# A change to a kernel

A Trainium2 kernel in raw Bass. Each change is traced through the code before it is run; then its result is given, and at the end why.

## The inputs

The reference program's inputs, by name, type and shape:

~~~text
L0_attn_x: float32 [2, 1024, 128]
L0_attn_Wq: float32 [128, 128]
L0_attn_bq: float32 [128]
L0_attn_Wk: float32 [128, 128]
L0_attn_bk: float32 [128]
L0_attn_Wv: float32 [128, 128]
L0_attn_bv: float32 [128]
L0_attn_Wa: float32 [16, 128]
L0_attn_ba: float32 [16]
L0_attn_Wb: float32 [16, 128]
L0_attn_bb: float32 [16]
L0_attn_conv_q: float32 [128, 1, 4]
L0_attn_conv_k: float32 [128, 1, 4]
L0_attn_conv_v: float32 [128, 1, 4]
L0_attn_Wo: float32 [128, 128]
L0_attn_bo: float32 [128]
L0_ffn_w_gate: float32 [352, 128]
L0_ffn_w_up: float32 [352, 128]
L0_ffn_w_down: float32 [128, 352]
L1_attn_Wqkv: float32 [128, 384]
L1_attn_bqkv: float32 [384]
L1_attn_Wproj: float32 [128, 128]
L1_attn_bproj: float32 [128]
L1_ffn_gate_w: float32 [128, 8]
L1_ffn_sh_gate: float32 [128, 256]
L1_ffn_sh_up: float32 [128, 256]
L1_ffn_sh_down: float32 [256, 128]
L1_ffn_rt_gate: float32 [8, 128, 256]
L1_ffn_rt_up: float32 [8, 128, 256]
L1_ffn_rt_down: float32 [8, 256, 128]
~~~

## The kernel

This version passes the check below. Parts that the changes do not touch are left out, as marked.

~~~python
import concourse.bass as bass
from concourse import mybir
from contextlib import ExitStack
F32 = mybir.dt.float32
BF16 = mybir.dt.bfloat16
I32 = mybir.dt.int32
ALU = mybir.AluOpType
ACT = mybir.ActivationFunctionType
AX = mybir.AxisListType
BATCH, SEQ, D = 2, 1024, 128
TOKENS = BATCH * SEQ
P = 128
TILES = TOKENS // P
# ... lines 14 to 30 left out
class Kernel:
    def __init__(self, nc, ctx):
        self.nc, self.ctx, self.stage = nc, ctx, 0
        self.x = self.sb("residual", [P, TILES, D])
        self.ident = self.sb("ident", [P, P])
# ... lines 36 to 40 left out
    def sb(self, name, shape, dt=F32, ctx=None):
        return (ctx or self.ctx).enter_context(self.nc.sbuf_tensor(name, shape, dt))
# ... lines 43 to 49 left out
    def in_stage(self, stage, *args):
        self.stage_sems = []
        stage(self, *args)
        self.nc.clear_and_free_semaphores(self.stage_sems)
        self.nc.all_engine_barrier()
        self.stage_sems = None
LN_STEPS = 7
class Norm:
    def __init__(self, k, tag, ctx, xn=None):
# ... lines 59 to 65 left out
        self.xn = xn if xn is not None else k.sb(f"xn{tag}", [P, TILES, D], ctx=ctx)
# ... lines 67 to 70 left out
    def on_vector_stats(self, ch):
# ... lines 72 to 81 left out
        nc.vector.tensor_scalar(self.var[:, :], tmp[:, 4, :], 1.0 / D, LN_EPS, ALU.mult, ALU.add).then_inc(self.s_var, 1)
# ... lines 83 to 88 left out
    def on_vector_apply(self, dve):
        dve.wait_ge(self.s_rstd, 1)
        for t in range(TILES):
            self.nc.vector.tensor_scalar(self.xn[:, t, :], self.k.x[:, t, :], self.mean[:, t:t + 1],
                                         self.rstd[:, t:t + 1], ALU.subtract, ALU.mult).then_inc(self.s_xn, 1)
class Quant:
# ... lines 95 to 99 left out
        self.xs = k.sb(f"q_xs{tag}", [P, width], ctx=ctx)
# ... lines 101 to 107 left out
    def on_vector(self, ch, src, slot, s_y):
        nc, xs, magic = self.nc, self.xs[:, :], self.magic[:, slot, :]
# ... lines 110 to 121 left out
def prepare(k, x_in, w_gate, w_up, w_down):
    nc = k.nc
    with ExitStack() as ctx:
# ... lines 125 to 132 left out
        with nc.Block() as block:
            @block.sync
            def _(sp):
                sp.dma_start(raw[:, 6 * D:], w_down).then_inc(s_w, 16)
                for m, w in enumerate((w_gate, w_up)):
                    sp.dma_start(raw[:, (3 * m) * D:(3 * m + 2) * D].rearrange("p (t c) -> p t c", t=2),
                                 w[0:2 * P, :].rearrange("(t p) c -> p t c", p=P)).then_inc(s_w, 16)
                    sp.dma_start(raw[0:FF - 2 * P, (3 * m + 2) * D:(3 * m + 3) * D], w[2 * P:FF, :]).then_inc(s_w, 16)
                sp.dma_start(k.x[:, :, :], x_in.rearrange("b (t p) c -> p (b t) c", p=P)).then_inc(s_x, 16)
                sp.wait_ge(s_x, 16)
            @block.gpsimd
            def _(pool):
                nc.gpsimd.memset(k.ident[:, :], 0.0).then_inc(k.s_ident, 1)
                pool.wait_ge(k.s_ident, 1)
                nc.gpsimd.affine_select(out=k.ident[:, :], in_=k.ident[:, :], compare_op=ALU.not_equal, fill=1.0,
                                        base=0, pattern=[[-1, P]], channel_multiplier=1).then_inc(k.s_ident, 1)
                pool.wait_ge(s_dve, Quant.STEPS + 1)
                q.on_gpsimd_round(0).then_inc(s_round, 1)
                pool.wait_ge(s_round, 1)
                q.on_gpsimd_scale(quantised[:, :], 0).then_inc(s_wq, 1)
            @block.vector
            def _(dve):
                ch = Chain(dve, s_dve)
                for m in range(2):
                    ins = nc.vector.memset(raw[FF - 2 * P:P, (3 * m + 2) * D:(3 * m + 3) * D], 0.0)
                ch.link(ins)
                dve.wait_ge(s_w, 5 * 16)
                q.on_vector(ch, raw[:, :], 0, s_y)
            @block.tensor
            def _(pe):
                pe.wait_ge(k.s_ident, 2)
                pe.wait_ge(s_wq, 1)
                for m in range(2):
                    for t, (o, n) in enumerate(KT):
                        nc.tensor.transpose(tp[:, m, o:o + n], quantised[0:n, (3 * m + t) * D:(3 * m + t + 1) * D],
                                            k.ident[0:n, 0:n])
                for t, (o, n) in enumerate(KT):
                    ins = nc.tensor.transpose(tp[0:n, 2, t * D:(t + 1) * D], quantised[:, 6 * D + o:6 * D + o + n],
                                              k.ident[:, :])
                ins.then_inc(s_tp, 1)
            @block.scalar
            def _(act):
                act.wait_ge(s_tp, 1)
                for m in range(2):
                    nc.scalar.copy(k.gu_wT[:, m * FF:(m + 1) * FF], tp[:, m, 0:FF])
                nc.scalar.copy(k.down_wT[:, 0:2, :].rearrange("p t c -> p (t c)"), tp[:, 2, 0:2 * D])
                nc.scalar.copy(k.down_wT[0:KT[2][1], 2, :], tp[0:KT[2][1], 2, 2 * D:3 * D])
def fp4_ffn(k, tag):
# ... lines 181 to 183 left out
    with ExitStack() as ctx:
# ... lines 185 to 194 left out
                def _(dve):
                    ch = Chain(dve, s_dve)
                    ln.on_vector_stats(ch)
                    ln.on_vector_apply(dve)
                    for h in range(2):
                        dve.wait_ge(ln.s_xn, (h + 1) * HALF)
                        q.on_vector(ch, ln.xn[:, h * HALF:(h + 1) * HALF, :].rearrange("p t c -> p (t c)"), h, None)
                    assert ch.n == LN_STEPS + 2 * Quant.STEPS
                @block.gpsimd
                def _(pool):
                    ln.on_gpsimd(pool)
                    for h in range(2):
                        pool.wait_ge(s_dve, LN_STEPS + (h + 1) * Quant.STEPS)
                        q.on_gpsimd_round(h).then_inc(s_round, 1)
                        pool.wait_ge(s_round, h + 1)
                        q.on_gpsimd_scale(xq[:, h * HALF:(h + 1) * HALF, :].rearrange("p t c -> p (t c)"), h).then_inc(s_xq, 1)
                @block.tensor
                def _(pe):
                    for h in range(2):
                        pe.wait_ge(s_xq, h + 1)
                        for t in range(h * HALF, (h + 1) * HALF):
                            ins = nc.tensor.transpose(tp[:, t // 4, (t % 4) * P:(t % 4 + 1) * P], xq[:, t, :], k.ident[:, :])
                            if t % 4 == 3:
                                ins.then_inc(s_tp, 1)
                @block.scalar
                def _(act):
                    for g in range(4):
                        act.wait_ge(s_tp, g + 1)
                        nc.scalar.copy(xqT[:, g * 4 * P:(g + 1) * 4 * P], tp[:, g, :])
        with ExitStack() as inner:
# ... lines 225 to 234 left out
            s_gu, s_silu, s_h, s_dve, s_round, s_hq, s_tp, s_hqT, s_yd, s_res = (k.sem(f"{n}{tag}") for n in names)
            PER = Quant.STEPS + 1
            with nc.Block() as block:
                @block.tensor
                def _(pe):
# ... lines 240 to 257 left out
                    for j in range(PAIRS):
# ... lines 259 to 264 left out
                        if j >= 1:
                            pe.wait_ge(s_res, j)
                        project()
                @block.scalar
                def _(act):
                    for j in range(PAIRS):
                        act.wait_ge(s_gu, j + 1)
                        if j >= 1:
                            act.wait_ge(s_h, j)
                        nc.scalar.activation(silu[:, :, :], gu[:, :, 0, 0:FF], ACT.Silu).then_inc(s_silu, 1)
                        act.wait_ge(s_tp, j + 1)
                        if j >= 1:
                            act.wait_ge(s_yd, j)
                        nc.scalar.copy(hqT[:, :, 0:2, :].rearrange("p s t c -> p s (t c)"), tp[:, :, 0:2 * P])
                        nc.scalar.copy(hqT[0:KT[2][1], :, 2, :], tp[0:KT[2][1], :, 2 * P:3 * P]).then_inc(s_hqT, 1)
                @block.vector
                def _(dve):
                    ch = Chain(dve, s_dve)
                    def residual(j):
                        dve.wait_ge(s_yd, j + 1)
                        xs = k.x[:, 2 * j:2 * j + 2, :].rearrange("p t c -> p (t c)")
                        nc.vector.scalar_tensor_tensor(xs, y[:, 0:2 * D], 0.5, xs, ALU.mult, ALU.add).then_inc(s_res, 1)
                    for j in range(PAIRS):
                        dve.wait_ge(s_silu, j + 1)
                        nc.vector.tensor_tensor(h[:, :, :], silu[:, :, :], gu[:, :, 1, 0:FF], ALU.mult).then_inc(s_h, 1)
# ... lines 290 to 297 left out
                def _(pool):
                    for j in range(PAIRS):
                        pool.wait_ge(s_dve, (j + 1) * Quant.STEPS)
                        q.on_gpsimd_round(j % 2).then_inc(s_round, 1)
                        pool.wait_ge(s_round, j + 1)
                        if j >= 1:
                            pool.wait_ge(s_tp, j)
                        q.on_gpsimd_scale(hq[:, :, :].rearrange("p s c -> p (s c)"), j % 2).then_inc(s_hq, 1)
# ... lines 306 to 310 left out
        def _(sp):
            sp.dma_start(out.rearrange("b (t p) c -> p (b t) c", p=P), k.x[:, :, :]).then_inc(s_out, 16)
            sp.wait_ge(s_out, 16)
HEADS = 16
DH = D // HEADS
# ... lines 316 to 319 left out
BANK = 512
NORM_EPS = 1e-6
def transposed_norm(k, tag, xnT, xn=None):
# ... lines 323 to 329 left out
            def _(dve):
                ln.on_vector_stats(Chain(dve, s_dve))
                ln.on_vector_apply(dve)
            @block.gpsimd
            def _(pool):
                ln.on_gpsimd(pool)
            @block.tensor
            def _(pe):
                for t in range(TILES):
                    pe.wait_ge(ln.s_xn, t + 1)
                    ins = nc.tensor.transpose(tp[:, t // 4, (t % 4) * P:(t % 4 + 1) * P], ln.xn[:, t, :], k.ident[:, :])
                    if t % 4 == 3:
                        ins.then_inc(s_tp, 1)
            @block.scalar
            def _(act):
                for g in range(4):
                    act.wait_ge(s_tp, g + 1)
                    nc.scalar.copy(xnT[:, g * 4 * P:(g + 1) * 4 * P], tp[:, g, :])
def delta_constants(k, ctx):
# ... lines 349 to 355 left out
    with nc.Block() as block:
        @block.gpsimd
        def _(pool):
            nc.gpsimd.memset(k.ones[:, :], 1.0).then_inc(s_m, 1)
            nc.gpsimd.memset(k.place[:, :, :], 0.0).then_inc(s_m, 1)
            pool.wait_ge(s_m, 2)
            m3 = lambda t: t[:, :].rearrange("p (h d) -> p h d", d=DH)
            nc.gpsimd.affine_select(out=m3(k.same_head), in_=m3(k.ones), compare_op=ALU.is_ge, fill=0.0, base=0,
                                    pattern=[[-DH, HEADS], [0, DH]], channel_multiplier=1).then_inc(s_m, 1)
            pool.wait_ge(s_m, 3)
            nc.gpsimd.affine_select(out=m3(k.same_head), in_=m3(k.same_head), compare_op=ALU.is_ge, fill=0.0,
                                    base=DH - 1, pattern=[[DH, HEADS], [0, DH]], channel_multiplier=-1).then_inc(s_m, 1)
        @block.vector
        def _(dve):
            dve.wait_ge(k.s_ident, 2)
            dve.wait_ge(s_m, 4)
            nc.vector.tensor_reduce(k.channel[:, :], k.ident[:, :].rearrange("p (h e) -> p e h", e=DH), AX.X,
                                    ALU.add).then_inc(s_v, 1)
            dve.wait_ge(s_v, 1)
            for e in range(DH):
                nc.vector.tensor_scalar(k.pick[:, e, :], k.same_head[:, :], k.channel[:, e:e + 1], None, ALU.mult)
                col = lambda t: t.rearrange("p (h d) -> p h d", d=DH)[:, :, e]
                nc.vector.tensor_copy(col(k.place[:, e, :]), col(k.same_head[:, :]))
# ... lines 379 to 421 left out
def delta_inputs(k, ctx, xnT, wT, gT, gwide, bias, taps, qT, kT, decay, nab, bv):
# ... lines 423 to 426 left out
    with ExitStack() as inner:
# ... lines 428 to 438 left out
        s_sel, s_inv, s_back = k.sem("s_sel"), k.sem("s_inv"), k.sem("s_back")
# ... lines 440 to 442 left out
        with nc.Block() as block:
            @block.gpsimd
            def _(pool):
                nc.gpsimd.memset(pad[:, :, :, 0:LEAD], 0.0)
                nc.gpsimd.memset(pad[:, :, :, LEAD + SEQ:PAD], 0.0).then_inc(s_pad, 1)
                nc.gpsimd.tensor_copy(from_row[:, :, :], k.ident[0:NN, 0:NN].unsqueeze(2).to_broadcast([NN, NN, P]))
                nc.gpsimd.memset(to_row[:, :, :], 0.0).then_inc(s_sel, 1)
                pool.wait_ge(s_sel, 1)
                nc.gpsimd.memset(to_row[:, :, :].rearrange("p a b -> p (a b)")[:, ::NN + 1], 1.0).then_inc(s_sel, 1)
                for m in range(2):
                    nc.gpsimd.tensor_copy(gwide[:, m, :].rearrange("p (h d) -> p h d", d=DH),
                                          gT[:, m, :].unsqueeze(2).to_broadcast([P, HEADS, DH])).then_inc(s_g, 1)
            @block.tensor
            def _(pe):
# ... lines 457 to 478 left out
                for n in range(NN):
                    if n >= 4:
                        pe.wait_ge(s_fin, n - 3)
                    nc.tensor.matmul(ps2[:, n % 4, :], from_row[:, n, :], norm[:, 1, :],
                                     start=True, stop=True).then_inc(s_back, 1)
# ... lines 484 to 507 left out
            def _(dve):
# ... lines 509 to 529 left out
                for n in range(NN):
                    m, c = n // NB, n % NB
                    dve.wait_ge(s_back, n + 1)
                    at = slice(c * BANK, (c + 1) * BANK)
                    nc.vector.tensor_tensor((qT, kT)[m][:, at], act_out[:, m, at], ps2[:, n % 4, :],
                                            ALU.mult).then_inc(s_fin, 1)
# ... lines 536 to 550 left out
            def _(pe):
                for n in range(NB * DH):
                    c, e = n // DH, n % DH
                    if n >= 8:
                        pe.wait_ge(s_ev[n % 2], (n - 8) // 2 + 1)
                    nc.tensor.matmul(ps[:, n % 8, :], k.pick[:, e, :], kT[:, c * BANK:(c + 1) * BANK],
                                     start=True, stop=True).then_inc(s_mm, 1)
            @block.scalar
            def _(act):
                for n in range(0, NB * DH, 2):
                    act.wait_ge(s_mm, n + 1)
                    nc.scalar.copy(target(n), source(n)).then_inc(s_ev[0], 1)
            @block.vector
            def _(dve):
                for n in range(1, NB * DH, 2):
                    dve.wait_ge(s_mm, n + 1)
                    nc.vector.tensor_copy(target(n), source(n)).then_inc(s_ev[1], 1)
def delta_scan(k, hist, decay, nab, bv, v3):
    nc = k.nc
    WIDE = NC * DH
    with ExitStack() as ctx:
# ... lines 572 to 581 left out
        spread = lambda ap: ap.unsqueeze(2).to_broadcast([P, NC, DH])
        def at(ap, t):
            return v3(ap)[:, :, t]
        def before(kind, t):
            return start[:, kind, :] if t == 0 else hist[:, kind, t - 1, :]
        with nc.Block() as block:
            @block.gpsimd
            def _(pool):
                nc.gpsimd.memset(start[:, 0, :], 0.0).then_inc(s_init, 1)
                nc.gpsimd.tensor_copy(by_chunk(start[:, 1, :]), k.channel[:, :].unsqueeze(1).to_broadcast([P, NC, DH])
                                      ).then_inc(s_init, 1)
                pool.wait_ge(s_init, 2)
                for t in range(CHUNK):
                    wait(pool, s_state1, t)
                    nc.gpsimd.tensor_tensor(by_chunk(decayed[:, 1, :]), by_chunk(before(1, t)), spread(at(decay[:, :], t)),
                                            ALU.mult).then_inc(s_dec1, 1)
                    wait(pool, s_state0, t)
                    nc.gpsimd.tensor_tensor(by_chunk(decayed[:, 0, :]), by_chunk(before(0, t)), spread(at(decay[:, :], t)),
                                            ALU.mult).then_inc(s_dec0, 1)
                    pool.wait_ge(s_wt1, t + 1)
                    nc.gpsimd.tensor_tensor(by_chunk(outer[:, 1, :]), spread(wt[:, 1, :]), by_chunk(hist[:, 0, t, :]),
                                            ALU.mult).then_inc(s_outer1, 1)
# ... lines 604 to 607 left out
            def _(dve):
                dve.wait_ge(s_init, 2)
                for t in range(CHUNK):
                    key = hist[:, 0, t, :]
                    wait(dve, s_state0, t)
                    nc.vector.tensor_tensor(prod[:, 0, :], before(0, t), key, ALU.mult).then_inc(s_prod, 1)
                    wait(dve, s_state1, t)
                    nc.vector.tensor_tensor(prod[:, 1, :], before(1, t), key, ALU.mult).then_inc(s_prod, 1)
# ... lines 616 to 618 left out
                    nc.vector.tensor_tensor(wt[:, 1, :], sk[:, 1, :], at(nab[:, :], t), ALU.mult).then_inc(s_wt1, 1)
                    nc.vector.tensor_reduce(sk[:, 0, :], by_chunk(prod[:, 0, :]), AX.X, ALU.add).then_inc(s_sk, 1)
                    dve.wait_ge(s_sk, 2 * t + 2)
                    nc.vector.tensor_tensor(wt[:, 0, :], sk[:, 0, :], at(nab[:, :], t), ALU.mult).then_inc(s_wt0, 1)
# ... lines 623 to 625 left out
                    nc.vector.tensor_tensor(by_chunk(outer[:, 0, :]), spread(wt[:, 0, :]), by_chunk(key),
                                            ALU.mult).then_inc(s_outer0, 1)
# ... lines 628 to 631 left out
def delta_starts(k, hist, qT, z):
    nc = k.nc
    LAST = CHUNK - 1
    with ExitStack() as ctx:
# ... lines 636 to 640 left out
        s_fin, s_chain, s_R, s_T, s_S, s_z, s_zero = (
            k.sem(n) for n in ("s_fin2", "s_chain", "s_R", "s_T", "s_S", "s_z", "s_Rzero"))
        s_fin = [s_fin, k.sem("s_fin3")]
        ends = hist[:, :, LAST, :].rearrange("p k (b n e) -> p k b n e", b=BATCH, e=DH)
        def spread(kind, c):
            return (fin[:, kind, c % 4].rearrange("p b (h e) -> p b h e", e=DH),
                    ends[:, kind, :, c, :].unsqueeze(2).to_broadcast([P, BATCH, HEADS, DH]))
        with nc.Block() as block:
            @block.gpsimd
            def _(pool):
                nc.gpsimd.memset(R[:, 0, :, :], 0.0).then_inc(s_R, BATCH)
                for c in range(CHUNKS - 1):
                    if c >= 4:
                        pool.wait_ge(s_chain, BATCH * (c - 3))
                    nc.gpsimd.tensor_copy(*spread(0, c)).then_inc(s_fin[0], 1)
            @block.tensor
            def _(pe):
                def wide(kind, c, b):
                    return fin[:, kind, c % 4, b, :]
                def z_of(c):
# ... lines 661 to 664 left out
                    ins.then_inc(s_z, 1)
                for c in range(CHUNKS):
# ... lines 667 to 669 left out
                    for b in range(BATCH):
                        pe.wait_ge(s_R, BATCH * c + b + 1)
                        if c < CHUNKS - 1:
                            nc.tensor.matmul(psR[:, b, 0:P], wide(0, c, b), k.ident[:, :], start=True, stop=False)
                            nc.tensor.matmul(psR[:, b, 0:P], wide(1, c, b), R[:, c % 2, b, :],
# ... lines 675 to 677 left out
                    for b in range(BATCH):
                        ins = nc.tensor.transpose(psS[:, c % 2, b, :], R[:, c % 2, b, :], k.ident[:, :])
# ... lines 680 to 684 left out
            def _(dve):
                def weigh_own(t):
                    st = hist[:, 0, t, :].rearrange("p (n e) -> p n e", e=DH)
                    qv = qT[:, :].rearrange("p (n t) -> p n t", t=CHUNK)[:, :, t].unsqueeze(2).to_broadcast([P, NC, DH])
                    nc.vector.tensor_tensor(st, st, qv, ALU.mult)
                for c in range(CHUNKS - 1):
                    for b in range(BATCH):
# ... lines 692 to 694 left out
                        nc.vector.tensor_tensor(R[:, (c + 1) % 2, b, :], psR[:, b, 0:P], k.same_head[:, :],
                                                ALU.mult).then_inc(s_R, 1)
# ... lines 697 to 700 left out
            def _(act):
# ... lines 702 to 707 left out
                for c in range(CHUNKS):
# ... lines 709 to 711 left out
                    if c >= 2:
                        act.wait_ge(s_z, c - 1)
                    nc.scalar.copy(S[:, c % 2], psS[:, c % 2, 0:BATCH]).then_inc(s_S, 1)
def delta_out(k, hist, z, v3, oT, woT, bo):
    nc = k.nc
    NB = TOKENS // BANK
    PERB = BANK // CHUNK
    PER_TILE = BANK // P
    with ExitStack() as ctx:
        ps = k.ps("out_ps", [P, NB, BANK], ctx=ctx)
        s_weighed, s_ready, s_o, s_copied, s_y = (k.sem(n) for n in ("s_weighed", "s_ready", "s_o", "s_ocopied", "s_y"))
        rows = hist[:, :, :, :].rearrange("p k t (n e) -> p k n t e", e=DH)
        with nc.Block() as block:
            @block.tensor
            def _(pe):
                def sums(kind, c, start, stop):
                    for e in range(DH):
                        ins = nc.tensor.matmul(ps[:, c, :], k.place[:, e, :], rows[:, kind, c * PERB:(c + 1) * PERB, :, e],
# ... lines 730 to 752 left out
            def _(dve):
                for c in range(NB):
                    at = slice(c * PERB, (c + 1) * PERB)
                    own, other = (hist[:, kind, :, :].rearrange("p t (n e) -> p t n e", e=DH)[:, :, at, :] for kind in range(2))
                    zv = v3(z[:, :])[:, at, :].rearrange("p n t -> p t n").unsqueeze(3).to_broadcast([P, CHUNK, PERB, DH])
                    nc.vector.tensor_tensor(other, other, zv, ALU.mult).then_inc(s_weighed, 1)
# ... lines 759 to 761 left out
                for c in range(NB):
                    dve.wait_ge(s_y, c + 1)
                    xs = k.x[:, PER_TILE * c:PER_TILE * (c + 1), :].rearrange("p t c -> p (t c)")
                    nc.vector.tensor_tensor(xs, xs, z[:, c * BANK:(c + 1) * BANK], ALU.add)
            @block.scalar
            def _(act):
                for c in range(NB):
                    act.wait_ge(s_o, c + 1)
                    nc.scalar.copy(oT[:, c * BANK:(c + 1) * BANK], ps[:, c, :]).then_inc(s_copied, 1)
EXPERTS = 8
# ... lines 772 to 777 stand in the diff
        self.shared_gu = k.sb("m_shared_gu", [P, 2, INNER], ctx=ctx)
        self.shared_down = k.sb("m_shared_down", [P, HALVES, D], ctx=ctx)
        self.gu = k.sb("m_gu", [P, EXPERTS, 2 * INNER], ctx=ctx)
        self.down = k.sb("m_down", [P, EXPERTS, HALVES * D], ctx=ctx)
        self.before = k.sb("m_before", [P, P], ctx=ctx)
        self.ones = k.sb("m_ones", [P, P], ctx=ctx)
# ... lines 784 to 789 stand in the diff
        nc = k.nc
        with nc.Block() as block:
            @block.sync
            def _(sp):
                sp.dma_start(self.router[:, :], w["gate_w"]).then_inc(self.s_w, 16)
                sp.dma_start(self.shared_gu[:, 0, :], w["sh_gate"]).then_inc(self.s_w, 16)
                sp.dma_start(self.shared_gu[:, 1, :], w["sh_up"]).then_inc(self.s_w, 16)
                sp.dma_start(self.shared_down[:, :, :], w["sh_down"].rearrange("(t p) c -> p t c", p=P)).then_inc(self.s_w, 16)
                for m, name in enumerate(("rt_gate", "rt_up")):
                    sp.dma_start(self.gu[:, :, m * INNER:(m + 1) * INNER], w[name].rearrange("e p i -> p e i")).then_inc(self.s_w, 16)
                sp.dma_start(self.down[:, :, :].rearrange("p e (t c) -> p e t c", c=D),
                             w["rt_down"].rearrange("e (t p) c -> p e t c", p=P)).then_inc(self.s_w, 16)
            @block.gpsimd
            def _(pool):
                nc.gpsimd.memset(self.ones[:, :], 1.0).then_inc(self.s_c, 1)
                pool.wait_ge(self.s_c, 1)
                nc.gpsimd.affine_select(out=self.before[:, :], in_=self.ones[:, :], compare_op=ALU.is_gt, fill=0.0,
                                        base=0, pattern=[[1, P]], channel_multiplier=-1)
# ... lines 808 to 813 stand in the diff
        where = k.sb(f"where{tag}", [P, TILES], I32, ctx=ctx)
        which = k.sb(f"which{tag}", [P, SLOTS], I32, ctx=ctx)
        s_scattered = k.sem(f"s_scattered{tag}")
# ... lines 817 to 827 stand in the diff
    with ExitStack() as ctx:
        f = lambda name, shape: k.sb(f"{name}{tag}", shape, ctx=ctx)
        logits = k.ps(f"logits{tag}", [P, BANK], ctx=ctx)
        counts = k.ps(f"counts{tag}", [P, 2, BANK], ctx=ctx)
        top, score, first = f("top", [P, TILES]), f("score", [P, TILES]), f("first", [P, TILES])
# ... lines 833 to 837 left out
        ended = f("ended", [P, SLOTS, EXPERTS])
        spot, owner, owner2 = f("spot", [P, TILES]), f("owner", [P, SLOTS]), f("owner2", [P, SLOTS])
        te = lambda ps: ps[:, 0:TILES * EXPERTS].rearrange("p (t e) -> p t e", e=EXPERTS)
        s_lg, s_top, s_sc, s_hot, s_cnt, s_dve = (k.sem(f"{n}{tag}") for n in ("s_lg", "s_top", "s_sc", "s_hot", "s_cnt", "s_rdve"))
        with nc.Block() as block:
            @block.tensor
            def _(pe):
                pe.wait_ge(moe.s_w, moe.LOADS * 16)
                for t in range(TILES):
                    ins = nc.tensor.matmul(logits[:, t * EXPERTS:(t + 1) * EXPERTS], xnT[:, t * P:(t + 1) * P],
                                           moe.router[:, :], start=True, stop=True)
                ins.then_inc(s_lg, 1)
                pe.wait_ge(s_hot, 1)
                hot = onehot[:, :, :].rearrange("p t e -> p (t e)")
                nc.tensor.matmul(counts[:, 0, 0:TILES * EXPERTS], moe.before[:, :], hot, start=True, stop=True)
                nc.tensor.matmul(counts[:, 1, 0:TILES * EXPERTS], moe.ones[:, :], hot, start=True, stop=True).then_inc(s_cnt, 1)
            @block.scalar
            def _(act):
                act.wait_ge(s_top, 1)
                nc.scalar.activation(score[:, :], top[:, :], ACT.Sigmoid).then_inc(s_sc, 1)
            @block.vector
            def _(dve):
                ch = Chain(dve, s_dve)
                wide = lambda t, shape: t.unsqueeze(2).to_broadcast(shape)
                dve.wait_ge(s_lg, 1)
                nc.vector.tensor_reduce(top[:, :], te(logits), AX.X, ALU.max).then_inc(s_top, 1)
                dve.wait_ge(s_top, 1)
                ch.link(nc.vector.tensor_tensor(eq[:, :, :], te(logits), wide(top[:, :], TE), ALU.is_equal))
                ch.link(nc.vector.tensor_tensor(ordered[:, :, :], eq[:, :, :], moe.falling[:, :].unsqueeze(1).to_broadcast(TE), ALU.mult))
# ... lines 867 to 873 stand in the diff
                for step in (1, 2, 4, 8):
                    src, dst = upto[a], upto[1 - a]
                    ch.mark(nc.vector.tensor_copy(dst[:, 0:step, :], src[:, 0:step, :]))
                    ch.link(nc.vector.tensor_tensor(dst[:, step:, :], src[:, step:, :], src[:, 0:TILES - step, :], ALU.add))
                    a = 1 - a
# ... lines 879 to 881 left out
                ch.link(nc.vector.tensor_tensor(more[:, :, :], wide(total[:, TILES - 1, :], [P, EXPERTS, TILES]),
                                                moe.full[:, :].unsqueeze(1).to_broadcast([P, EXPERTS, TILES]), ALU.is_gt))
                ch.link(nc.vector.tensor_reduce(tiles[0][:, :], more[:, :, :], AX.X, ALU.add))
                for n, step in enumerate((1, 2, 4)):
# ... lines 886 to 888 left out
                ch.mark(nc.vector.tensor_tensor(ended[:, :, :], tiles[3][:, :].unsqueeze(1).to_broadcast([P, SLOTS, EXPERTS]),
                                                wide(moe.slot[:, :], [P, SLOTS, EXPERTS]), ALU.is_le))
                ch.link(nc.vector.tensor_tensor(tiles[4][:, :], tiles[3][:, :], tiles[0][:, :], ALU.subtract))
                ch.mark(nc.vector.tensor_reduce(owner[:, :], ended[:, :, :], AX.X, ALU.add))
                for t in range(TILES):
                    ins = nc.vector.scalar_tensor_tensor(rank[:, t, :], tiles[4][:, :], float(P), rank2[:, t, :], ALU.mult, ALU.add)
                ch.link(ins)
                ch.mark(nc.vector.tensor_scalar(owner2[:, :], owner[:, :], EXPERTS - 1.0, None, ALU.min))
                ch.link(nc.vector.tensor_tensor(picked[:, :, :], rank[:, :, :], onehot[:, :, :], ALU.mult))
                ch.mark(nc.vector.tensor_copy(which[:, :], owner2[:, :]))
                ch.link(nc.vector.tensor_reduce(spot[:, :], picked[:, :, :], AX.X, ALU.add))
                nc.vector.tensor_copy(where[:, :], spot[:, :])
def moe_shared(k, moe, xnT, xs, where, rows_dram, s_scattered, tag):
    nc = k.nc
    NB = TOKENS // BANK
    with ExitStack() as ctx:
# ... lines 905 to 908 left out
        s_gu, s_silu, s_h, s_y, s_res = (k.sem(f"{n}{tag}") for n in ("s_sgu", "s_ssilu", "s_sh", "s_sy", "s_sres"))
        with nc.Block() as block:
            @block.gpsimd
            def _(pool):
                for t in range(TILES):
                    nc.gpsimd.indirect_dma_start(out=rows_dram[:, :],
                                                 out_offset=bass.IndirectOffsetOnAxis(ap=where[:, t:t + 1], axis=0),
                                                 in_=xs[:, t, :], in_offset=None).then_inc(s_scattered, 16)
                pool.wait_ge(s_scattered, 16 * TILES)
            @block.tensor
            def _(pe):
                def down(c):
                    for half in range(HALVES):
                        pe.wait_ge(s_h, HALVES * c + half + 1)
                    if c >= 2:
                        pe.wait_ge(s_res, c - 1)
                    for t in range(BANK // P):
                        for half in range(HALVES):
                            ins = nc.tensor.matmul(y[:, c % 2, t * D:(t + 1) * D], hT[:, half, t * P:(t + 1) * P],
                                                   moe.shared_down[:, half, :], start=(half == 0), stop=(half == HALVES - 1))
                    ins.then_inc(s_y, 1)
                for c in range(NB):
                    for half in range(HALVES):
                        if c >= 1:
                            pe.wait_ge(s_h, HALVES * (c - 1) + half + 1)
                        for m in range(2):
                            ins = nc.tensor.matmul(gu[:, half, m, :], moe.shared_gu[:, m, half * P:(half + 1) * P],
# ... lines 936 to 939 left out
            def _(act):
                for n in range(NB * HALVES):
                    act.wait_ge(s_gu, n + 1)
                    if n >= 2:
                        act.wait_ge(s_h, n - 1)
                    nc.scalar.activation(silu[:, n % 2, :], gu[:, n % 2, 0, :], ACT.Silu).then_inc(s_silu, 1)
            @block.vector
            def _(dve):
                def residual(c):
                    dve.wait_ge(s_y, c + 1)
                    xr = k.x[:, 4 * c:4 * c + 4, :].rearrange("p t c -> p (t c)")
                    nc.vector.scalar_tensor_tensor(xr, y[:, c % 2, :], 0.5, xr, ALU.mult, ALU.add).then_inc(s_res, 1)
                for n in range(NB * HALVES):
                    dve.wait_ge(s_silu, n + 1)
                    if n >= 2:
                        dve.wait_ge(s_y, n // 2)
                    nc.vector.tensor_tensor(hT[:, n % 2, :], silu[:, n % 2, :], gu[:, n % 2, 1, :], ALU.mult).then_inc(s_h, 1)
# ... lines 957 to 968 stand in the diff
        hT = k.sb(f"r_hT{tag}", [P, 2, INNER], ctx=ctx)
        results = k.sb(f"results{tag}", [P, SLOTS, D], ctx=ctx)
        back = k.sb(f"back{tag}", [P, TILES, D], ctx=ctx)
        tpx = k.ps(f"r_tpx{tag}", [P, 2, BANK], ctx=ctx)
        gu = k.ps(f"r_gu{tag}", [P, 2, BANK], ctx=ctx)
        tph = k.ps(f"r_tph{tag}", [P, 2, BANK], ctx=ctx)
        y = k.ps(f"r_y{tag}", [P, 2, BANK], ctx=ctx)
        names = ("s_rowsall", "s_tx", "s_xT", "s_rgu", "s_rsilu", "s_rh", "s_th", "s_hT", "s_ry", "s_rres", "s_stored", "s_backall")
        s_rows, s_tx, s_xT, s_gu, s_silu, s_h, s_th, s_hT, s_y, s_res, s_stored, s_back = (k.sem(f"{n}{tag}") for n in names)
        s_rows = [k.sem(f"s_rows{n}{tag}") for n in range(LOADS)]
        s_back = [k.sem(f"s_back{n}{tag}") for n in range(4)]
        tiled = lambda dram: dram.rearrange("(s p) c -> p s c", p=P)
        with nc.Block() as block:
            @block.sync
# ... lines 983 to 998 stand in the diff
                        pe.wait_ge(s_h, j - 1)
                    e = pe.value_load(which[0:1, j:j + 1], min_val=0, max_val=EXPERTS - 1)
                    nc.tensor.matmul(gu[:, j % 2, :], rowsT[:, j % 2, :], moe.gu[:, bass.ds(e, 1), :],
                                     start=True, stop=True).then_inc(s_gu, 1)
                    return e
                def turn_h(j):
# ... lines 1005 to 1007 left out
                    for t in range(HALVES):
                        ins = nc.tensor.transpose(tph[:, j % 2, t * P:(t + 1) * P], h[:, j % 2, t * P:(t + 1) * P], k.ident[:, :])
                    ins.then_inc(s_th, 1)
                def down(j, e):
                    pe.wait_ge(s_hT, j + 1)
                    if j >= 2:
                        pe.wait_ge(s_res, j - 1)
                    for t in range(HALVES):
                        ins = nc.tensor.matmul(y[:, j % 2, 0:D], hT[:, j % 2, t * P:(t + 1) * P],
                                               moe.down[:, bass.ds(e, 1), t * D:(t + 1) * D], start=(t == 0), stop=(t == HALVES - 1))
# ... lines 1018 to 1021 left out
                for j in range(SLOTS):
                    if j + 1 < SLOTS:
                        owner[j + 1] = gate_up(j + 1)
                    if j + 2 < SLOTS:
# ... lines 1026 to 1029 left out
                down(SLOTS - 1, owner.pop(SLOTS - 1))
            @block.scalar
            def _(act):
                def columns(j):
                    act.wait_ge(s_tx, j + 1)
                    if j >= 2:
                        act.wait_ge(s_gu, j - 1)
                    nc.scalar.copy(rowsT[:, j % 2, :], tpx[:, j % 2, 0:P]).then_inc(s_xT, 1)
# ... lines 1038 to 1044 left out
                for j in range(SLOTS):
# ... lines 1046 to 1049 left out
                    if j + 2 < SLOTS:
# ... lines 1051 to 1053 left out
            def _(dve):
                def result(j):
                    dve.wait_ge(s_y, j + 1)
                    nc.vector.tensor_copy(results[:, j, :], y[:, j % 2, 0:D]).then_inc(s_res, 1)
                for j in range(SLOTS):
                    dve.wait_ge(s_silu, j + 1)
                    if j >= 2:
                        dve.wait_ge(s_th, j - 1)
                    nc.vector.tensor_tensor(h[:, j % 2, :], silu[:, j % 2, :], gu[:, j % 2, INNER:2 * INNER], ALU.mult).then_inc(s_h, 1)
                    if j >= 2:
                        result(j - 2)
# ... lines 1065 to 1095 stand in the diff
PRODUCTS = 6
MAXROW = PRODUCTS * DH
HALFP = P // BATCH
SCALE = float(DH) ** -0.5
MASKED = -1e30
# ... lines 1101 to 1119 left out
MASKS = [[k for k, (j, par) in enumerate(item) if PLACE[j] % 2 == par] for item in ITEMS]
# ... lines 1121 to 1134 left out
def group_with(u):
    return u // NST * len(VALUES) + next(g for g, items in enumerate(VALUES) if u % NST in items)
# ... lines 1137 to 1148 left out
def ring_table():
# ... lines 1150 to 1156 left out
    place = {x: n for n, x in enumerate(order)}
    return {x: (n % SLOTS_ST, order[n - SLOTS_ST] if n >= SLOTS_ST else None) for x, n in place.items()}
def causal_attention(k, w, parts_dram, tag="_c"):
    nc = k.nc
    NB = TOKENS // BANK
# ... lines 1162 to 1164 left out
    with ExitStack() as ctx:
# ... lines 1166 to 1171 left out
        wide = k.sb("c_wide", [P, 2, D], ctx=ctx)
# ... lines 1173 to 1177 left out
        xnT = k.sb("xnT_c", [P, TOKENS], ctx=ctx)
# ... lines 1179 to 1214 left out
        with nc.Block() as block:
            @block.sync
            def _(sp):
# ... lines 1218 to 1220 left out
                sp.dma_start(wide[:, 0, :], w["bqkv"][2 * D:].rearrange("(a n) -> a n", a=1).to_broadcast([P, D])).then_inc(s_w, 16)
                sp.dma_start(wide[:, 1, :], w["bproj"].rearrange("(a n) -> a n", a=1).to_broadcast([P, D])).then_inc(s_w, 16)
                sp.dma_start(wp[:, :], w["wproj"]).then_inc(s_w, 16)
                for n in range(NQK):
                    c, m = n // 2, n % 2
                    sp.wait_ge(s_lo, n + 1)
                    for s0, part, count in COPIES[m]:
                        src = parts[:, n % RING, part:part + count, :] if count else parts[:, n % RING, part:part + 1, :].to_broadcast([P, 2, BANK])
                        sp.dma_start(parts_dram[m, :, :, s0:s0 + (count or 2), c * BANK:(c + 1) * BANK].rearrange("h d s t -> (h d) s t"),
                                     src).then_inc(s_out[n % RING], 16)
                    if n == 0:
                        sp.wait_ge(s_ones, 1)
                        for b in range(BATCH):
                            o = HALFP * b + MAXROW
                            sp.dma_start(KA[o:o + PARTS, :, :], ones[:, :].unsqueeze(1).to_broadcast([PARTS, HEADS, SEQ])).then_inc(s_fill, 16)
                for r in range(RING):
                    sp.wait_ge(s_out[r], 16 * len(COPIES[r % 2]) * NQK // RING)
                def gather(g):
                    h0, h1 = GROUPS[g]
                    for b in range(BATCH):
                        o, at = HALFP * b, slice(b * SEQ, (b + 1) * SEQ)
                        for m, dst in enumerate((QA, KA)):
# ... lines 1243 to 1260 left out
                rows = outs = 0
                for u in range(-1, HEADS * NST + 1):
                    while rows < rows_due(u):
                        send_rows(rows)
                        if EARLY + rows < len(GROUPS):
                            gather(EARLY + rows)
                        rows += 1
# ... lines 1268 to 1271 left out
            def _(pool):
# ... lines 1273 to 1283 left out
                nc.gpsimd.tensor_copy(sel[:, :, :, :], k.ident[:, :].rearrange("p (h s) -> p s h", s=DH).unsqueeze(3).to_broadcast(
                    [P, DH, HEADS, DH])).then_inc(s_set, 1)
                pool.wait_ge(s_set, 5)
                for n, base in enumerate((0, HALFP, -HALFP)):
                    nc.gpsimd.affine_select(out=shifted[:, n, :], in_=zb[:, :], compare_op=ALU.not_equal, fill=1.0, base=base,
                                            pattern=[[-1, P]], channel_multiplier=1).then_inc(s_set, 1)
                    nc.gpsimd.affine_select(out=shifted[:, 3 + n, :], in_=zb[:, :], compare_op=ALU.is_ge, fill=MASKED, base=base,
                                            pattern=[[-1, P]], channel_multiplier=1).then_inc(s_set, 1)
                pool.wait_ge(s_set, 11)
                for n, t in enumerate((idm, future)):
# ... lines 1294 to 1302 left out
                nc.gpsimd.tensor_tensor(k.x[:, :, :], k.x[:, :, :], wide[:, 1, :].unsqueeze(1).to_broadcast([P, TILES, D]),
# ... lines 1304 to 1320 left out
                def causal(u):
                    _, pieces = pieces_of(u)
                    starts = [pieces[m][3] + P * (PLACE[pieces[m][0]] // 2 - pieces[m][2]) for m in MASKS[u % NST]]
                    if starts:
                        pool.wait_ge(s_pt, u + 1)
                        for n, at in enumerate(starts):
                            diag = PT[:, u % PRING, :, at:at + P]
                            ins = nc.gpsimd.affine_select(out=diag, in_=diag, compare_op=ALU.is_ge, fill=0.0, base=0,
                                                          pattern=[[0, BATCH], [1, P]], channel_multiplier=-1)
                        ins.then_inc(s_mk, 1)
                rows = 0
                for u in range(-1, HEADS * NST):
                    while rows < (HEADS if u >= ENDED else maxima_due(u) // NMX):
                        split(rows)
                        rows += 1
# ... lines 1336 to 1338 left out
            def _(dve):
# ... lines 1340 to 1356 left out
                for g in range(4):
                    dve.wait_ge(s_v, g + 1)
                    b, j0 = g * 4 // QT, g * 4 % QT
                    nc.vector.tensor_tensor(V[:, b, j0:j0 + 4, :, 0:DH], bank[:, g, :].rearrange("p (j h d) -> p j h d", j=4, d=DH),
                                            wide[:, 0, :].rearrange("p (h d) -> p h d", d=DH).unsqueeze(1).to_broadcast([P, 4, HEADS, DH]),
# ... lines 1362 to 1378 left out
                for b in range(BATCH):
                    for par in range(2):
# ... lines 1381 to 1383 left out
                        nc.vector.tensor_tensor(y, y, bank[:, g, :].rearrange("p (n c) -> p n c", c=P), ALU.mult).then_inc(s_yn, 1)
# ... lines 1385 to 1390 left out
            def _(act):
# ... lines 1392 to 1418 left out
                rows = outs = 0
                for u in range(-1, HEADS * NST + 1):
# ... lines 1421 to 1425 left out
                    while rows < rows_due(u):
                        rows_out(rows)
                        rows += 1
# ... lines 1429 to 1432 left out
            def _(pe):
                def turn_tiles(c):
                    for t in range(4 * c, 4 * c + 4):
                        pe.wait_ge(ln.s_xn, t + 1)
                        o = PLACE[t % QT] % HALFQ * P
                        ins = nc.tensor.transpose(bank[:, c, o:o + P], ln.xn[:, t, :], k.ident[:, :])
# ... lines 1439 to 1461 left out
                def group_of(h):
                    return next(g for g, (h0, h1) in enumerate(GROUPS) if h0 <= h < h1)
                def max_item(m):
# ... lines 1465 to 1476 left out
                    for n, (i, spot) in enumerate(blocks):
# ... lines 1478 to 1503 left out
                def value_group(a):
# ... lines 1505 to 1510 left out
                    todo = [(k, u, x) for u in (h * NST + i for i in items) for k, x in enumerate(pieces_of(u)[1])]
# ... lines 1512 to 1517 left out
                maxima = rows = values = 0
                for u in range(-1, HEADS * NST):
# ... lines 1520 to 1524 left out
                    while rows < rows_due(u):
                        max_to_rows(rows)
                        rows += 1
# ... lines 1528 to 1542 left out
                    o = PLACE[t % QT] * P
                    ins = nc.tensor.matmul(bank[:, 4 + t // 4, (t % 4) * D:(t % 4 + 1) * D], YT[:, t // QT, o:o + P],
                                           wp[:, :], start=True, stop=True)
                    if t % 4 == 3:
                        ins.then_inc(s_y, 1)
# ... lines 1548 to 1568 stand in the diff
    import concourse.bacc as bacc
    from concourse.bass_utils import run_bass_kernel_spmd
    d0 = {n[len("L0_attn_"):]: np.asarray(v) for n, v in inputs.items() if n.startswith("L0_attn_")}
    arrays = {"x": d0["x"], "woT": d0["Wo"].T, "bo": d0["bo"].reshape(1, D)}
# ... lines 1573 to 1587 left out
    aps = {n: nc.dram_tensor(f"in_{n}", v.shape, mybir.dt.from_np(v.dtype), kind="ExternalInput").ap()
           for n, v in arrays.items()}
    out = nc.dram_tensor("out", (BATCH, SEQ, D), F32, kind="ExternalOutput").ap()
    build_program(nc, aps, out)
    r = run_bass_kernel_spmd(nc, [{f"in_{n}": v for n, v in arrays.items()}], core_ids=[0])
    return r.results[0]["out"]
~~~

## The check

Each version is built for the chip and then run in the instruction-level simulator with its race detector on. The run must end, and the outputs must be finite and agree with the reference within bounds. A version can fail by a data race, a semaphore race, a deadlock, NaN or inf, wrong values, a read of memory that it has not written, or a refusal by the build. The simulator fills memory that was never written with NaN and refuses most reads of bytes that still belong to an earlier tile.

## Change 1, to the kernel above

~~~diff
--- before.py
+++ after.py
@@ -772,6 +772,7 @@
 INNER = 256
 HALVES = INNER // P
 SLOTS = TILES + EXPERTS
+WIDE_ROW = D + 4
 class Moe:
     def __init__(self, k, ctx):
         self.router = k.sb("m_router", [P, EXPERTS], ctx=ctx)
@@ -784,6 +785,7 @@
         self.falling = k.sb("m_falling", [P, EXPERTS], ctx=ctx)
         self.full = k.sb("m_full", [P, TILES], ctx=ctx)
         self.slot = k.sb("m_slot", [P, SLOTS], ctx=ctx)
+        self.token = k.sb("m_token", [P, TILES], I32, ctx=ctx)
         self.s_w, self.s_c = k.sem("s_mw"), k.sem("s_mc")
         self.LOADS = 7
     def load(self, k, w):
@@ -808,6 +810,7 @@
                 for t, base, step in ((self.falling, EXPERTS, -1), (self.full, 0, P), (self.slot, 0, 1)):
                     nc.gpsimd.iota(t[:, :], pattern=[[step, t.shape[1]]], base=base, channel_multiplier=0,
                                    allow_small_or_imprecise_dtypes=True)
+                nc.gpsimd.iota(self.token[:, :], pattern=[[P, TILES]], base=0, channel_multiplier=1)
 def moe_ffn(k, moe, rows_dram, result_dram, tag):
     nc = k.nc
     with ExitStack() as ctx:
@@ -817,11 +820,11 @@
         with ExitStack() as inner:
             xn = k.sb(f"xn{tag}", [P, TILES, D], ctx=inner)
             xnT = k.sb(f"xnT{tag}", [P, TOKENS], ctx=inner)
-            xs = k.sb(f"xs{tag}", [P, TILES, D], ctx=inner)
+            xs = k.sb(f"xs{tag}", [P, TILES, WIDE_ROW], ctx=inner)
             transposed_norm(k, tag, xnT, xn)
             moe_route(k, moe, xn, xnT, xs, where, which, tag)
             moe_shared(k, moe, xnT, xs, where, rows_dram, s_scattered, tag)
-        moe_routed(k, moe, where, which, rows_dram, result_dram, tag)
+        moe_routed(k, moe, which, rows_dram, result_dram, tag)
 def moe_route(k, moe, xn, xnT, xs, where, which, tag):
     nc = k.nc
     TE = [P, TILES, EXPERTS]
@@ -867,7 +870,8 @@
                 ch.link(nc.vector.tensor_reduce(first[:, :], ordered[:, :, :], AX.X, ALU.max))
                 nc.vector.tensor_tensor(onehot[:, :, :], ordered[:, :, :], wide(first[:, :], TE), ALU.is_equal).then_inc(s_hot, 1)
                 dve.wait_ge(s_sc, 1)
-                nc.vector.tensor_tensor(xs[:, :, :], xn[:, :, :], wide(score[:, :], [P, TILES, D]), ALU.mult)
+                nc.vector.tensor_tensor(xs[:, :, 0:D], xn[:, :, :], wide(score[:, :], [P, TILES, D]), ALU.mult)
+                nc.vector.tensor_copy(xs[:, :, D:D + 1].bitcast(I32), moe.token[:, :].unsqueeze(2))
                 dve.wait_ge(s_cnt, 1)
                 ch.link(nc.vector.tensor_copy(upto[0][:, :, :], te(counts[:, 1, :])))
                 a = 0
@@ -957,12 +961,12 @@
                     if n % 2 == 1 and n >= 3:
                         residual(n // 2 - 1)
                 residual(NB - 1)
-def moe_routed(k, moe, where, which, rows_dram, result_dram, tag):
+def moe_routed(k, moe, which, rows_dram, result_dram, tag):
     nc = k.nc
     LOADS = 6
     PART = SLOTS // LOADS
     with ExitStack() as ctx:
-        rows = k.sb(f"rows{tag}", [P, SLOTS, D], ctx=ctx)
+        rows = k.sb(f"rows{tag}", [P, SLOTS, WIDE_ROW], ctx=ctx)
         rowsT = k.sb(f"rowsT{tag}", [P, 2, P], ctx=ctx)
         silu = k.sb(f"r_silu{tag}", [P, 2, INNER], ctx=ctx)
         h = k.sb(f"r_h{tag}", [P, 2, INNER], ctx=ctx)
@@ -983,16 +987,17 @@
             def _(sp):
                 for n in range(LOADS):
                     sp.dma_start(rows[:, n * PART:(n + 1) * PART, :], tiled(rows_dram)[:, n * PART:(n + 1) * PART, :]).then_inc(s_rows[n], 16)
-                for n in range(LOADS):
-                    sp.wait_ge(s_res, (n + 1) * PART)
-                    sp.dma_start(tiled(result_dram)[:, n * PART:(n + 1) * PART, :], results[:, n * PART:(n + 1) * PART, :]).then_inc(s_stored, 16)
+                sp.wait_ge(s_stored, 16 * SLOTS)
+                for g in range(4):
+                    sp.dma_start(back[:, 4 * g:4 * g + 4, :], result_dram[4 * g * P:4 * (g + 1) * P, :].rearrange("(t p) c -> p t c", p=P)
+                                 ).then_inc(s_back[g], 16)
             @block.tensor
             def _(pe):
                 def to_columns(j):
                     pe.wait_ge(s_rows[j // PART], 16)
                     if j >= 2:
                         pe.wait_ge(s_xT, j - 1)
-                    nc.tensor.transpose(tpx[:, j % 2, 0:P], rows[:, j, :], k.ident[:, :]).then_inc(s_tx, 1)
+                    nc.tensor.transpose(tpx[:, j % 2, 0:P], rows[:, j, 0:D], k.ident[:, :]).then_inc(s_tx, 1)
                 def gate_up(j):
                     pe.wait_ge(s_xT, j + 1)
                     if j >= 2:
@@ -1065,31 +1070,39 @@
                 result(SLOTS - 2)
                 result(SLOTS - 1)
                 for g in range(4):
-                    dve.wait_ge(s_back[g], 16 * 4)
+                    dve.wait_ge(s_back[g], 16)
                     xr = k.x[:, 4 * g:4 * g + 4, :].rearrange("p t c -> p (t c)")
                     nc.vector.scalar_tensor_tensor(xr, back[:, 4 * g:4 * g + 4, :].rearrange("p t c -> p (t c)"), 0.5, xr,
                                                    ALU.mult, ALU.add)
             @block.gpsimd
             def _(pool):
-                pool.wait_ge(s_stored, 16 * LOADS)
-                for t in range(TILES):
-                    nc.gpsimd.indirect_dma_start(out=back[:, t, :], out_offset=None, in_=result_dram[:, :],
-                                                 in_offset=bass.IndirectOffsetOnAxis(ap=where[:, t:t + 1], axis=0)).then_inc(s_back[t // 4], 16)
-def clear_rows(k, rows_dram):
+                for n in range(LOADS):
+                    pool.wait_ge(s_rows[n], 16)
+                for j in range(SLOTS):
+                    pool.wait_ge(s_res, j + 1)
+                    nc.gpsimd.indirect_dma_start(out=result_dram[:, :],
+                                                 out_offset=bass.IndirectOffsetOnAxis(ap=rows[:, j, D:D + 1].bitcast(I32), axis=0),
+                                                 in_=results[:, j, :], in_offset=None).then_inc(s_stored, 16)
+def clear_rows(k, rows_drams):
     nc = k.nc
     s_z, s_c = k.sem("s_zeroed"), k.sem("s_cleared")
     with ExitStack() as ctx:
-        zero = k.sb("zero", [P, D], ctx=ctx)
+        blank = k.sb("blank", [P, WIDE_ROW], ctx=ctx)
         with nc.Block() as block:
+            @block.gpsimd
+            def _(pool):
+                nc.gpsimd.iota(blank[:, D:WIDE_ROW].bitcast(I32), pattern=[[0, WIDE_ROW - D]], base=TOKENS, channel_multiplier=1
+                               ).then_inc(s_z, 1)
             @block.vector
             def _(dve):
-                nc.vector.memset(zero[:, :], 0.0).then_inc(s_z, 1)
+                nc.vector.memset(blank[:, 0:D], 0.0).then_inc(s_z, 1)
             @block.sync
             def _(sp):
-                sp.wait_ge(s_z, 1)
-                sp.dma_start(rows_dram.rearrange("(s p) c -> p s c", p=P),
-                             zero[:, :].unsqueeze(1).to_broadcast([P, SLOTS, D])).then_inc(s_c, 16)
-                sp.wait_ge(s_c, 16)
+                sp.wait_ge(s_z, 2)
+                for n, rows_dram in enumerate(rows_drams):
+                    sp.dma_start(rows_dram.rearrange("(s p) c -> p s c", p=P),
+                                 blank[:, :].unsqueeze(1).to_broadcast([P, SLOTS, WIDE_ROW])).then_inc(s_c, 16)
+                sp.wait_ge(s_c, 32)
 QT = SEQ // P
 PARTS = 3
 COPIES = (((0, 0, 3), (3, 0, 2), (5, 0, 1)), ((3, 0, 3), (0, 1, 1), (1, 0, 0)))
@@ -1548,21 +1561,21 @@
 def build_program(nc, a, out):
     with ExitStack() as ctx:
         k = Kernel(nc, ctx)
-        rows_dram = nc.dram_tensor("sorted_rows", (SLOTS * P, D), F32, kind="Internal").ap()
-        result_dram = nc.dram_tensor("sorted_results", (SLOTS * P, D), F32, kind="Internal").ap()
+        rows_drams = [nc.dram_tensor(f"sorted_rows{n}", (SLOTS * P, WIDE_ROW), F32, kind="Internal").ap() for n in range(2)]
+        result_dram = nc.dram_tensor("routed_results", (TOKENS + P, D), F32, kind="Internal").ap()
         parts_dram = nc.dram_tensor("qk_parts_dram", (2, HEADS, DH, PRODUCTS, TOKENS), BF16, kind="Internal").ap()
         with ExitStack() as first:
             k.ffn_weights(first)
             prepare(k, a["x"], a["w_gate"], a["w_up"], a["w_down"])
-            clear_rows(k, rows_dram)
+            clear_rows(k, rows_drams)
             k.in_stage(fp4_ffn, "_f1")
             k.in_stage(delta_attention, a)
             k.in_stage(fp4_ffn, "_f2")
         moe = Moe(k, ctx)
         moe.load(k, a)
-        k.in_stage(moe_ffn, moe, rows_dram, result_dram, "_m1")
+        k.in_stage(moe_ffn, moe, rows_drams[0], result_dram, "_m1")
         k.in_stage(causal_attention, a, parts_dram)
-        k.in_stage(moe_ffn, moe, rows_dram, result_dram, "_m2")
+        k.in_stage(moe_ffn, moe, rows_drams[1], result_dram, "_m2")
         store(k, out)
 def kernel(**inputs):
     import numpy as np
~~~

### Trace

1. Hunks in order.
   - `WIDE_ROW = D + 4` is 132 columns.
   - `Moe` gains `token`, [128, 16] int32. `load` fills it with an iota on GpSimd.
   - `xs` becomes [P, 16, 132], and `where` leaves the call of `moe_routed`.
   - `moe_route` writes `xs[:, :, 0:D]` and then column D with the token number.
   - `rows` becomes [P, 24, 132]. SP now waits `s_stored` at 16 * SLOTS and loads `back` with four plain DMAs on `s_back[g]`. The transpose reads `rows[:, j, 0:D]`.
   - The vector wait on `s_back[g]` falls from 64 to 16. Pool scatters `results[:, j, :]` by the indices in column D of `rows`.
   - `clear_rows` writes a `blank` row to two DRAM buffers, with `s_z` at 2 and `s_c` at 32.
   - `build_program` makes two `sorted_rows` and a `routed_results` of (TOKENS + P, D).

2. `token` values. Pattern [[128, 16]], base 0 and multiplier 1 give 128t + p: t=0, p=0 is 0; t=7, p=5 is 901; t=15, p=127 is 2047. `back` is read as "(t p) c -> p t c", the same numbering. The iota is in the load Block and the reader is in a later Block of another stage, the same handover that `falling`, `full` and `slot` have. The code behind Block's exit is not printed. All three older iotas and this one sit on Pool and write separate tensors.

3. The vector copy. `nc.vector.tensor_copy(xs[:, :, D:D + 1].bitcast(I32), moe.token[:, :].unsqueeze(2))` has shapes [128,16,1] on both sides. The vector engine's fp32 arithmetic is exact below 2^24, so 2047 would survive even that. The byte offset 512 in a 528-byte row is a multiple of 4. It does not overlap the preceding write of columns 0:D. Its reader is the scatter in the next Block, as for the multiply. Operands are legal.

4. Columns D+1 to D+3 of `xs`: who writes them? The printed writers cover 0:128 and 128 only. The scatter has `in_=xs[:, t, :]`, 132 columns, so 12 bytes per row are read with no writer under that name. Are they NaN? `xs` is allocated from space that earlier stages used. `hist` alone holds both kinds over CHUNK by NC*DH, by its views 2 * 2048 * 8 * 4 = 131072 bytes per partition if NC * CHUNK is TOKENS. `xs` begins after `k.x` (8 KiB), `moe.gu` (16 KiB), `moe.down` (8 KiB), small tables, `xn` and `xnT` (16 KiB), so it probably falls on bytes already written. No compute reads those three columns afterwards: the transpose takes 0:D and the index takes D:D+1. Results cannot be altered. A complaint about an unwritten read remains possible but is not shown.

5. `clear_rows`. The iota writes columns 128 to 131 with 2048 + p, the memset writes 0 to 127, disjoint. Each adds 1 to `s_z`, and only the total of 2 is awaited, so neither order nor source matters. Two DMAs add 16 each to `s_c`, and 32 is the full sum, meaning both have landed. The DRAM rows are fully written, pad included. The second buffer stays clean for `_m2`, so no stale token number from `_m1` survives there.

6. Loading rows. `rows[:, 0:4, :]` and the DRAM view both have width 132. Pool waits all six `s_rows[n]` at 16 before its first index read. The values are semaphore-complete there.

7. Pool loop. j=0: `pool.wait_ge(s_res, 1)`, index from `rows[:, 0, D:D+1]`, data `results[:, 0, :]`. j=12: wait 13. j=23: wait 24, and `result(23)` supplies the last increment. Vector alone increments `s_res`, in order. Vector waits for `s_back` only after `result(SLOTS - 1)`, and SP waits 16 * 24 = 384 on `s_stored`, the total of 24 scatters. No cycle: PE, ACT and vector do not wait on Pool before that. No partial wait on `s_stored` exists.

8. Index bounds. Real rows carry 0..2047, blank rows 2048..2175, and the destination has 2176 rows. Within one scatter, real tokens are unique and a blank at partition p goes to 2048 + p. The Trainium skill's DMA page demands unique indices within one scatter, and this holds.

9. Do two different scatters meet? The number of used slots is the sum of ceil(n_e / 128) over eight experts. With 2048 tokens it is at most 16 + 7 = 23, so at least one slot is wholly blank. If counts are not multiples of 128, partial last tiles are blank at their high partitions too. If they all are multiples, 16 slots are used and 8 are wholly blank. In either case some p has blanks in at least two slots: for example slot 23 and a partial tile both write row 2048 + 127 of `result_dram`.

10. What orders those two writes? Between scatters only `pool.wait_ge(s_res, j + 1)` stands, which tracks vector copies. `s_stored` is awaited by SP at the end only. Issue order on Pool's queue is not completion order: the Trainium skill's DMA page says that data descriptors of one queue may finish their writes out of order and that DMAs on different engines have no order; only the completion semaphore gives one. So write and write on the same DRAM bytes are unordered. The scatter in `moe_shared` lacks waits too, but its destinations are distinct token places, so it shows nothing about this overlap.

11. Does the overlap alter values? Blank rows hold zeros, which give zero through the matmuls and Silu(0)*0, so all writers store zero. Rows 2048 and above are never read back: `back` reads 0..2047. This is a race without a numeric effect.

12. Reading back. Each of the 2048 tokens is in one slot, so all rows 0..2047 are written. SP starts after 384, and vector waits 16 on each of four separate semaphores, one DMA each. In `_m2`, the writes follow the stage barrier and the completed `_m1` reads.

13. Space: `xs` grows by 256 bytes, `rows` by 384 and `token` by 64 per partition. The total cannot be formed from printed lines.

14. Weighing. Arithmetic, waits and bounds agree. The leading fault is the set of concurrent scatters onto the spare rows 2048 + p, unordered on every routing. Whether the detector resolves indirect rows on one queue is not printed, so a pass stays quite possible. Second is the unwritten three-column pad. The forecast is a data race on `result_dram`, first met in `_m1`.

Verdict before the run: it fails with a data race (chance of passing: 46 in 100).

### Result

The version read memory that it had not written, or went out of bounds.

~~~text
RuntimeError: Attempt to read data for sbuf tensor xs_m1 (id: 128) accessed memory that's potentially conflicting with
  - q_yx_f2 (line 42, 
~~~

## Trying a fix

Step 4 found this: the read of `xs_m1` takes in unwritten pad bytes, here ones that still belong to `q_yx_f2`; the message is cut after "(line 42,". A repair can write columns D to `WIDE_ROW`. Broadcasting the token copy does so and keeps the full-row scatter.

~~~diff
--- before.py
+++ after.py
@@ -872,5 +872,6 @@
                 dve.wait_ge(s_sc, 1)
                 nc.vector.tensor_tensor(xs[:, :, 0:D], xn[:, :, :], wide(score[:, :], [P, TILES, D]), ALU.mult)
-                nc.vector.tensor_copy(xs[:, :, D:D + 1].bitcast(I32), moe.token[:, :].unsqueeze(2))
+                nc.vector.tensor_copy(xs[:, :, D:WIDE_ROW].bitcast(I32),
+                                      moe.token[:, :].unsqueeze(2).to_broadcast([P, TILES, WIDE_ROW - D]))
                 dve.wait_ge(s_cnt, 1)
                 ch.link(nc.vector.tensor_copy(upto[0][:, :, :], te(counts[:, 1, :])))
~~~

The multiply and the copy now write all 132 columns of `xs` before the scatter's Block, in both expert stages. No space or semaphore count changes. The main risk is the fault behind it: scatters of different slots write the same spare rows 2048 + p of `result_dram` with no wait on `s_stored` between them. The detector may report that as a race, although the values agree, so a pass is only somewhat likelier than not. Chance of passing: 60 in 100.

The patched version failed with a data race.

~~~text
RaceCondition: Single-core race (core 0)
WRITE(routed_results) without proper synchronization with prior op WRITE(routed_results) that updates s_stored_m1 to 48, but this WRITE only waited on s_stored_m1 >= 0 since its last clear or decrement (64 increments before that are not counted). Both are SDMA packets (numbered per (queue, engine) ring, over the whole run, in the order their producers registered them): prior is packet #18 on SWDGE queue 0 (qPoolDynamic) engine 9; current is packet #20 on SWDGE queue 0 (qPoolDynamic) engine 9: same ring (engine 9), but no packet from #18 up to (not including) #20 carries DMB or WB, and a bit on [cut]
[cut]
~~~

### A second try, on top of the first

The pad fault is gone; the race that steps 9 and 10 described now shows. Packets #18 and #20 of ring 9 both write `routed_results`. The earlier one raises `s_stored_m1` to 48 = 3 * 16, the scatter of j = 2; the later one waited on no count of that semaphore. Blank rows at partition p of every slot carry the index 2048 + p, so scatters of two slots with blanks there meet. The loop awaits only `s_res`, and one ring does not order a write after an earlier write. The message's tail is cut. The change set this off with its Pool loop and shared spare rows. A repair can order the scatters or separate their spare rows; waiting for the full 16 * j leaves buffers and indices unchanged. The scatters in `moe_shared` have distinct destinations and need nothing.

~~~diff
--- before.py
+++ after.py
@@ -1082,4 +1082,6 @@
                 for j in range(SLOTS):
                     pool.wait_ge(s_res, j + 1)
+                    if j >= 1:
+                        pool.wait_ge(s_stored, 16 * j)
                     nc.gpsimd.indirect_dma_start(out=result_dram[:, :],
                                                  out_offset=bass.IndirectOffsetOnAxis(ap=rows[:, j, D:D + 1].bitcast(I32), axis=0),
~~~

Before scatter j, exactly j scatters have been issued, so 16 * j means that all of them have landed. That orders every overlap on the spare rows, and the increments of scatter j come after the wait. SP still needs 384 for its loads. No cycle arises, since a scatter needs only results and index rows, and no space is added. What remains is a fault in `_m2` or the values that the race still hid. Chance of passing: 88 in 100.

The patched version passed the check.

The pass confirms both patches together, in the simulator (not on a chip). The wait cures the race, and the broadcast had already moved the run past the refused read. The wait orders more than is needed: slots without blank rows never share a destination, yet each scatter now awaits all earlier ones. That gives up their overlap. Separate spare rows per slot, with their indices filled in `clear_rows` and a larger `result_dram`, would keep it. By the printed code the race could not change the output on a chip either: the overlapping writes fall on rows 2048 and above, and `back` reads only rows 0 to 2047. The wait gives those writes the order that the check demands, and no value of the output depends on it.

## Why change 1 failed

The check refuses most reads of bytes that still belong to an earlier tile. Before the change `xs` had D columns and the multiply wrote all of them. The change made it 132 columns wide, wrote 129 of them and let the scatter read all 132. On a chip the three words left over in each row would carry stale bytes to DRAM and into `rows`, where the printed readers take only `rows[:, j, 0:D]` and `rows[:, j, D:D + 1]`.

The second fault falls under the Trainium skill's DMA page: a kernel orders two DMA writes to the same bytes by waiting for the full completion count of the first. The old plain stores went to disjoint rows and needed no such wait between them.

The trace in hindsight. Step 4 found the real place. It then asked whether the bytes hold NaN, argued that earlier stages had probably filled them, and left a complaint "possible but is not shown". The check states that most reads of bytes still belonging to an earlier tile are refused, so stale bytes in this scatter's source fail as surely as blank ones. Reuse of an old place was an argument for failure.

Step 14 ranked the unordered write pair above it. `moe_shared` issues its scatters before `moe_routed` starts, so the refused read is met first on every schedule.

Steps 8 to 10 hold, and the run of the first try bears out the race: the detector does report two scatters on one ring. The race stood behind the pad fault. The patched version keeps the shared spare rows and orders their writers.

To carry over. When a row is padded and its reader takes the full width, add up the columns written under that name; this check refuses most reads of a gap, whether the bytes are blank or left by an earlier tensor. Then look for a second fault behind it: scatters that share spare rows need a completion wait or a plain GpSimd drain between them, or rows of their own.
